# A change to a kernel

A Trainium2 kernel in raw Bass. Each change is traced through the code before it is run; then its result is given, and at the end why.

## The inputs

From the reference program:

~~~python
kernel_name = 'mk_gnn_preln_d4_gnn_r8_034a32'
~~~

The reference program's inputs, by name, type and shape:

~~~text
x: float32 [6250, 128]
src: int32 [100000]
dst: int32 [100000]
edge_attr_64: float32 [100000, 64]
edge_weight: float32 [100000]
edge_weight1: float32 [100000, 1]
L0_gnn_Wf1: float32 [1, 64]
L0_gnn_bf1: float32 [64]
L0_gnn_Wf2: float32 [64, 64]
L0_gnn_bf2: float32 [64]
L0_gnn_Wi1: float32 [128, 128]
L0_gnn_bi1: float32 [128]
L0_gnn_Wi2: float32 [128, 128]
L0_gnn_bi2: float32 [128]
L0_gnn_gamma: float32 [128]
L0_gnn_beta: float32 [128]
L0_gnn_mov_mean: float32 [128]
L0_gnn_mov_var: float32 [128]
L1_gnn_W: float32 [2, 128, 128]
L1_gnn_att_src: float32 [2, 128]
L1_gnn_att_dst: float32 [2, 128]
L1_gnn_bias: float32 [2, 128]
L1_gnn_gamma: float32 [2, 128]
L1_gnn_beta: float32 [2, 128]
L2_gnn_global_state: float32 [64]
L2_gnn_Wm1: float32 [128, 256]
L2_gnn_bm1: float32 [128]
L2_gnn_Wm2: float32 [128, 128]
L2_gnn_bm2: float32 [128]
L2_gnn_Wu1: float32 [128, 320]
L2_gnn_bu1: float32 [128]
L2_gnn_Wu2: float32 [128, 128]
L2_gnn_bu2: float32 [128]
L2_gnn_ln_g: float32 [128]
L2_gnn_ln_b: float32 [128]
L3_gnn_W: float32 [128, 128]
L3_gnn_att_src: float32 [8, 16]
L3_gnn_att_dst: float32 [8, 16]
L3_gnn_bias: float32 [128]
~~~

## The kernel

This version passes the check below. Parts that the changes do not touch are left out, as marked.

~~~python
from contextlib import ExitStack, contextmanager
import concourse.bass as bass
from concourse import mybir
F32 = mybir.dt.float32
I32 = mybir.dt.int32
BF16 = mybir.dt.bfloat16
ALU = mybir.AluOpType
ACT = mybir.ActivationFunctionType
AX = mybir.AxisListType
P = 128
N = 6250
E = 100000
D = 128
# ... lines 14 to 19 left out
NBP = GN * NG
# ... lines 21 to 23 left out
G = 8
MAX_TILES = (E + NODE_TILES * (P - 1)) // P
NT = -(-MAX_TILES // (2 * G)) * 2 * G
ITERS = NT // (2 * G)
SLOTS = NT * P
NTP = NT + G
DEEP = 4
ROUNDS = ITERS * 2 // DEEP
# ... lines 32 to 37 left out
AW = D + 8
MW = 132
# ... lines 40 to 45 left out
class Steps:
    def __init__(self, eng, sem, start=0):
        self.eng, self.sem, self.start, self.n = eng, sem, start, 0
    def then(self, ins):
        ins.then_inc(self.sem, 1)
        self.n += 1
        self.eng.wait_ge(self.sem, self.start + self.n)
def later(i):
    return not (isinstance(i, int) and i == 0)
def looped(eng, n, body):
    body(0, True)
    with eng.Fori(1, n) as i:
        body(i, False)
def gnn(nc, a, out):
    ctx = ExitStack()
    names = [0]
    def sem(name):
        names[0] += 1
        return nc.alloc_semaphore(name=f"{name}_{names[0]}")
    @contextmanager
    def stage_of_work():
        before = nc.snapshot_sems()
# ... lines 68 to 77 left out
    oh_d = dram("onehots", [NT // G, P, G * P])
    turned_d = dram("onehots_turned", [NT // G, P, G * P], BF16)
    tab_d = [dram(f"node_table{i}", [NBP * P, w]) for i, w in enumerate((D + 1, D + 1, D, D + 8))]
    with ctx:
# ... lines 82 to 88 left out
        src_ix = sb("src_ix", [P, NT + DEEP * G], I32)
        tile_of_d = sb("tile_of_d", [1, NTP], I32)
        acc_of_d = sb("acc_of_d", [1, NTP], I32)
        acc_of_s = sb("acc_of_s", [1, NTP], I32)
# ... lines 93 to 95 left out
        XI = sb("XI", [P, NBP, D])
# ... lines 97 to 139 left out
        def apply_norm(v, then, tiles, o, i):
            for b in tiles:
# ... lines 142 to 151 left out
        def setup():
# ... lines 153 to 194 left out
            acc_i = [acc_of_d, acc_of_s]
# ... lines 196 to 206 left out
            with stage_of_work():
                attr_in, meta_in, scattered = ([sem(f"{n}{h}") for h in range(2)] for n in ("attr_in", "meta_in", "scattered"))
                tick, cleared, root_asked, root_done, chunk_ready, chunk_steps, x_in, msgs_padded = (
                    sem(n) for n in ("tick", "cleared", "root_asked", "root_done", "chunk_ready", "chunk_steps", "x_in",
                                     "msgs_padded"))
                attr_v = a["edge_attr_64"].rearrange("(p c) w -> p c w", c=EC)
                nodes_in = sem("nodes_in")
                consts, pads, edges_in, weights_in, filled, steps_v, steps_p = (
                    sem("consts"), sem("pads"), sem("edges_in"), sem("weights_in"), sem("filled"),
                    sem("steps_v"), sem("steps_p"))
                loop_a, loop_b, loop_c, counts_ready, offs_in_psum = (
                    sem(n) for n in ("loop_a", "loop_b", "loop_c", "counts_ready", "offs_in_psum"))
                filt_ready, cos_ready, upto_ready, upto_turned, reached_ready, tiles_counted = (
                    sem(n) for n in ("filt_ready", "cos_ready", "upto_ready", "upto_turned", "reached_ready", "tiles_counted"))
                tanh_ready, tanh_used = ([sem(f"{n}{h}") for h in range(2)] for n in ("tanh_ready", "tanh_used"))
                masked_s, slots_s, heads_in, att_ready, filter_taken = (
                    sem(n) for n in ("masked_s", "slots_s", "heads_in", "att_ready", "filter_taken"))
                wT_ready, wT_copied, cvec_ready, steps_a = sem("wT_ready"), sem("wT_copied"), sem("cvec_ready"), sem("steps_a")
                x_zero, bnv, bns = sem("x_zero"), sem("bnv"), sem("bns")
                NW = len(vec) + len(mat) + 7 + 9
                with nc.Block() as block:
                    @block.sync
                    def _(sp):
# ... lines 230 to 262 left out
                        def body(i, first):
                            if not first:
                                pad_messages(i * part, part)
                            for h in range(2):
                                if not first:
# ... lines 268 to 270 left out
                        looped(sp, scatter_rounds, body)
# ... lines 272 to 276 left out
                    def _(pool):
# ... lines 278 to 286 left out
                        st.then(pool.memset(src_ix[:, NT:NT + DEEP * G], 0))
# ... lines 288 to 311 left out
                        def body(i, first):
                            for h in range(2):
# ... lines 314 to 316 left out
                                if not (first and h == 0):
# ... lines 318 to 320 left out
                        looped(pool, NB2 // 2, body)
# ... lines 322 to 334 left out
                    def _(pe):
                        pe.wait_ge(consts, 1)
                        def body(i, first, last=False):
                            for h in range(2):
                                pe.wait_ge(tanh_ready[h], i * 2 + 2)
                                for q in range(2):
                                    ins = nc.tensor.matmul(bank[6 + q][0:EP, 0:EC // 2], diag[h][0:EP, 0:EP],
                                                           th[h][:, q * (EC // 2):(q + 1) * (EC // 2)],
                                                           start=first and h == 0, stop=last and h == 1)
# ... lines 344 to 380 left out
                    def _(act):
                        st = Steps(act, steps_a)
                        act.wait_ge(filt_ready, 1)
                        def body(i, first):
                            for h in range(2):
                                if not first:
# ... lines 387 to 392 left out
                        looped(act, NF // 2, body)
# ... lines 394 to 406 left out
                        def rounds(lo, hi):
                            def body(i, first):
                                for h in range(2):
                                    if first:
# ... lines 411 to 435 left out
                    def _(dve):
# ... lines 437 to 448 left out
                        def count_round(i, first):
                            for h in range(2):
                                for q in range(2):
                                    if not first:
# ... lines 453 to 456 left out
                        looped(dve, NB2 // 2, count_round)
# ... lines 458 to 520 left out
                        looped(dve, NB2 // 2 // unroll,
                               lambda i, first: [slot_round(i * unroll + k, 0, loop_b, (i * unroll + k) * 12, True)
# ... lines 523 to 586 left out
        class Dense:
            def __init__(self, work, roots=0, on_pool=None):
                steps, pool_steps, pool_done, asked, done = (
                    sem(n) for n in ("dense_steps", "pool_steps", "pool_done", "asked", "done"))
# ... lines 591 to 619 left out
        def take_product(dve, v, then, g, prod, taken, cols, after):
            for q in range(2):
                dve.wait_ge(prod, 2 * g + q + 1)
                after(v, then, g * GN + 2 * q, product_psum(g, q, cols))
            dve.sem_inc(taken, 1)
        def node_product(srcs, ws, after, before=None, normed=None, cols=D, w2=None, bias=None, store=None,
                         behind=None):
            k = len(srcs)
            norm_done, ready, turned, turned_sb, in_hid, hid_ready, prod, taken, steps, stored = (
                sem(n) for n in ("norm_done", "ready", "turned", "turned_sb", "in_hid", "hid_ready", "prod", "taken", "steps", "stored"))
            turns = 2 if k == 1 else 1
            with nc.Block() as block:
                @block.vector
                def _(dve):
# ... lines 634 to 642 left out
                    for g in range(NG):
                        if g + 2 < NG:
                            prepare(g + 2)
                        take_product(dve, v, then, g, prod, taken, cols, after)
                if store:
                    @block.sync
                    def _(sp):
                        table, rows_out, words = store
                        for g in range(NG):
                            sp.wait_ge(taken, g + 1)
                            sp.dma_start(table[g * GN * P:(g + 1) * GN * P, :].rearrange("(b p) w -> p b w", p=P),
# ... lines 654 to 662 left out
                def _(pe):
                    def turn(g):
                        if before:
                            pe.wait_ge(ready, g + 1)
                        elif normed:
                            pe.wait_ge(norm_done, g + 1)
                        for n in range(k):
                            if g >= turns:
                                pe.wait_ge(turned_sb, (g - turns) * k + n + 1)
                            buf = n if k > 1 else g % 2
                            for j in range(GN):
                                ins = nc.tensor.transpose(bank[buf][:, j * P:j * P + P], srcs[n][:, g * GN + j, 0:D], ident[:, :])
                            ins.then_inc(turned, 1)
                    def first(g):
                        pe.wait_ge(turned_sb, g * k + k)
                        if g:
                            pe.wait_ge(hid_ready, g)
# ... lines 680 to 683 left out
                    def last(g):
                        if w2 is None:
                            pe.wait_ge(turned_sb, g * k + k)
                        else:
                            pe.wait_ge(hid_ready, g + 1)
                        if g >= 2:
                            pe.wait_ge(taken, g - 1)
                        for j in range(GN):
# ... lines 692 to 697 left out
                            if j % 2:
                                ins.then_inc(prod, 1)
                    turn(0)
                    for g in range(NG):
                        if w2 is not None:
                            first(g)
                        if g + 1 < NG:
                            turn(g + 1)
                        last(g)
                @block.scalar
                def _(act):
                    def copy(g):
                        for n in range(k):
                            act.wait_ge(turned, g * k + n + 1)
                            if g >= turns:
                                if w2 is None:
                                    act.wait_ge(prod, 2 * (g - turns) + 2)
# ... lines 715 to 722 left out
                    for g in range(NG):
                        if normed and g + 2 < NG:
                            normed(g + 2).then_inc(norm_done, 1)
                        if w2 is not None:
                            act.wait_ge(in_hid, g + 1)
                            if g:
                                act.wait_ge(prod, 2 * g)
                            nc.scalar.activation(hid[:, :], bank[2][:, :], ACT.Relu, bias=bias[:, 0:1]).then_inc(hid_ready, 1)
                        if g + 1 < NG:
                            copy(g + 1)
        def softplus_product(src, w1, bias, w2, before, after):
            flat = [t[:, :, :].rearrange("p b f -> p (b f)") for t in (XI, Y)]
            words = GN * P
            ready, turned, turned_sb, in_hid, z_out, absolute, exps, logs, halves, prod, taken, steps = (
                sem(n) for n in ("ready", "turned", "turned_sb", "in_hid", "z_out", "absolute", "exps", "logs", "halves",
                                 "prod", "taken", "steps"))
            half_groups = (0, NG // 2, NG)
            half = [slice(half_groups[n] * words, half_groups[n + 1] * words) for n in range(2)]
            with nc.Block() as block:
                @block.vector
                def _(dve):
# ... lines 744 to 761 left out
                    for g in range(NG):
                        take_product(dve, v, then, g, prod, taken, D, after)
                @block.tensor
                def _(pe):
                    def turn(g):
                        pe.wait_ge(ready, g + 1)
                        if g >= 2:
                            pe.wait_ge(turned_sb, g - 1)
                        for j in range(GN):
                            ins = nc.tensor.transpose(bank[g % 2][:, j * P:j * P + P], src[:, g * GN + j, 0:D], ident[:, :])
                        ins.then_inc(turned, 1)
                    turn(0)
                    for g in range(NG):
                        if g + 1 < NG:
                            turn(g + 1)
# ... lines 777 to 781 left out
                    for g in range(NG):
# ... lines 783 to 785 left out
                        for j in range(GN):
# ... lines 787 to 789 left out
                            if j % 2:
                                ins.then_inc(prod, 1)
                @block.scalar
                def _(act):
                    def copy(g):
                        act.wait_ge(turned, g + 1)
# ... lines 796 to 814 left out
        HALVES = ROUNDS * DEEP
        Yflat = Y[:, :, :].rearrange("p b f -> p (b f)")
        oh = [Yflat[:, q * G * P:(q + 1) * G * P] for q in range(DEEP)]
        ohT = [oh[2 + h] for h in range(2)]
        ixr = [sb(f"ixr{q}", [P, G], I32) for q in range(DEEP)]
        ring = rows + [Yflat[:, 4 * G * P + h * G * AW:4 * G * P + (h + 1) * G * AW].rearrange("p (j w) -> p j w", j=G)
                       for h in range(DEEP - 2)]
        z = [sb(f"z{h}", [P, G, 8]) for h in range(2)]
        adc = sb("adc", [P, NBP * 48], BF16)
        turned_buf = sb("turned_buf", [P, DEEP * G * P // 2])
        words = G * P // 2
        ohbT = [turned_buf[:, q * words:(q + 1) * words].bitcast(BF16) for q in range(DEEP)]
        attrT = [turned_buf[0:EA, h * G * P:(h + 1) * G * P] for h in range(2)]
        pk = sb("pk", [P, G, 16])
        poolt, spt = sem("pool_tick"), sem("sync_tick")
# ... lines 830 to 832 left out
        def onehot(h, loc):
            return nc.vector.tensor_tensor(tiles_of_half(oh[h]), iota_row[:, :].unsqueeze(1).to_broadcast([P, G, P]),
                                           loc.to_broadcast([P, G, P]), ALU.is_equal)
        sums = [ACC[:, :, :].rearrange("p b w -> p (b w)"), Hflat]
        def node_tiles(engine, tiles, n):
            return nc.values_load_multi_w_load_instructions(
                tiles[0:1, bass.ds(n * G, G)], engines=[engine], min_val=0,
                max_val=(NODE_TILES - 1) * (AW if tiles is not tile_of_d else 1),
                skip_runtime_bounds_check_because="setup cuts them at NODE_TILES - 1")[1]
        def known(n, least):
# ... lines 843 to 872 stand in the diff
                nc.vector.tensor_tensor(acc, acc, places.at(q, j, w), ALU.add).then_inc(added, 1)
        def ahead(h):
            return (1, 0) if h == 0 else (0, 1)
# ... lines 876 to 883 stand in the diff
            with nc.Block() as block:
                @block.sync
                def _(sp):
                    def keep_onehots(i, h):
                        sp.wait_ge(oh_ready, 2 * i + h + 1)
                        sp.sem_inc(spt, 1)
                        sp.dma_start(oh_d[bass.ds(2 * i + h, 1)].rearrange("k p w -> (k p) w"), oh[h]) \
                            .then_inc(oh_out[h], 16)
                        sp.wait_ge(narrowed, 4 * i + 2 * h + 2)
# ... lines 893 to 895 left out
                    def body(i, first):
                        for h in range(2):
                            if not first:
# ... lines 899 to 904 left out
                            elif not first:
                                keep_onehots(i - 1, 1)
                    looped(sp, ITERS, body)
                    keep_onehots(ITERS - 1, 1)
                    for h in range(2):
                        sp.wait_ge(oh_out[h], 16 * ITERS)
                        sp.wait_ge(turned_out[h], 16 * ITERS)
                @block.vector
                def _(dve):
                    def prepare(i, h):
                        t = i * 2 * G + h * G
                        dve.wait_ge(rec_in[h], i * 16 + 16)
# ... lines 917 to 923 stand in the diff
                        t = i * 2 * G + h * G
                        if later(i):
                            dve.wait_ge(sent[h], i * (16 * G))
                        nc.vector.tensor_copy(rows[h][:, :, D:D + 1], fields[:, bass.ds(t, G), R_SLOC - EA:R_SLOC - EA + 1]) \
                            .then_inc(scaled[h], 1)
# ... lines 929 to 936 stand in the diff
                                                    ALU.mult).then_inc(scaled[h], 1)
                        dve.wait_ge(scaled[h], i * 4 + 4)
                        dve.sem_inc(psum_free, 1)
                    for h in range(2):
                        nc.vector.memset(rows[h][:, :, D:D + 8], 0.0).then_inc(cleared, 1)
                    nc.vector.memset(one1[:, :], 1.0)
# ... lines 943 to 958 left out
                @block.tensor
                def _(pe):
                    def turn(i, h):
                        pe.wait_ge(oh_ready, 2 * i + h + 1)
                        if later(i) or h:
                            pe.wait_ge(narrowed, i * 4 + 2 * h)
# ... lines 965 to 972 stand in the diff
                            pe.wait_ge(psum_free, i * 2 + h)
                        for j in range(G):
                            if j % 4 == 0:
                                pe.wait_ge(ohT_ready, i * 4 + 2 * h + j // 4 + 1)
# ... lines 977 to 985 stand in the diff
                            if not (last and h == 1):
                                turn(i + step, nh)
                            pick(i, h)
                    body(0, False)
                    with pe.Fori(1, ITERS - 1) as i:
                        body(i, False)
                    body(ITERS - 1, True)
                @block.scalar
                def _(act):
# ... lines 995 to 1005 stand in the diff
                @block.gpsimd
                def _(pool):
                    with pool.Fori(0, ITERS) as i:
                        for h in range(2):
                            pool.wait_ge(scaled[h], i * 4 + 4)
                            pool.sem_inc(poolt, 1)
# ... lines 1012 to 1017 left out
        def layer0_src_pass():
            deep, oh_deep = 8, 4
            msg_in, apart, distance, oh_ready = ([sem(f"{n}{q}") for q in range(deep)] for n in
                                                 ("msg_in", "apart", "distance", "oh_ready"))
            summed, added, odd_cleared = sem("summed"), sem("added"), sem("odd_cleared")
            msg_v = msg_d.rearrange("(k p j) w -> k p (j w)", p=P, j=G)
            places = [XI[:, :, :].rearrange("p b f -> p (b f)"), edge_buf[:, :]]
            sent_msgs = [t[:, q * G * MW:(q + 1) * G * MW] for t in places for q in range(t.shape[1] // (G * MW))][0:deep]
            by_tile = [m.rearrange("p (j w) -> p j w", w=MW) for m in sent_msgs]
            onehots = [oh[q % oh_deep] for q in range(deep)]
            rounds = HALVES // deep
            with nc.Block() as block:
                @block.sync
                def _(sp):
                    def body(i, first):
# ... lines 1033 to 1039 stand in the diff
                    looped(sp, rounds, body)
                @block.gpsimd
                def _(pool):
                    def body(i, first):
# ... lines 1044 to 1050 stand in the diff
                            nc.gpsimd.tensor_tensor(tiles_of_half(onehots[q]), iota_row[:, :].unsqueeze(1).to_broadcast([P, G, P]),
                                                    by_tile[q][:, :, D:D + 1].to_broadcast([P, G, P]), ALU.subtract) \
                                .then_inc(apart[q], 1)
                    looped(pool, rounds, body)
                @block.scalar
                def _(act):
                    def body(i, first):
                        for q in range(deep):
                            act.wait_ge(apart[q], i + 1)
                            nc.scalar.activation(onehots[q], onehots[q], ACT.Abs, bias=zero1[:, :]).then_inc(distance[q], 1)
                            act.wait_ge(distance[q], i + 1)
                            nc.scalar.activation(onehots[q], onehots[q], ACT.Relu, bias=one1[:, :], scale=-1.0) \
                                .then_inc(oh_ready[q], 1)
                    looped(act, rounds, body)
                @block.vector
                def _(dve):
# ... lines 1067 to 1073 stand in the diff
                    def body(i, first):
# ... lines 1075 to 1087 stand in the diff
            for j in range(G):
                pool.indirect_dma_start(ring[q][:, j, 0:w], None, table,
                                        bass.IndirectOffsetOnAxis(ap=ixr[q][:, j:j + 1], axis=0)).then_inc(rows_in[q], 16)
        a_dst, den = sb("a_dst", [P, NBP * 8]), sb("den", [P, NBP * 8])
        gmax, gmax_all = sb("gmax", [P, 8]), sb("gmax_all", [P, 8])
        def by_head(t, heads):
            return t[:, 0:NBP * heads].rearrange("p (b k) -> p b k", k=heads)
        def each_half(eng, body):
            for q in range(DEEP):
                body(0, q, q)
            with eng.Fori(1, ROUNDS - 1) as r:
                for q in range(DEEP):
                    body(r, q, r * DEEP + q)
            for q in range(DEEP):
                body(ROUNDS - 1, q, (ROUNDS - 1) * DEEP + q)
        def exists(n):
            return not isinstance(n, int) or n < HALVES
        def gat_pass(table, heads, meanwhile):
# ... lines 1106 to 1111 left out
            maxed, reduced, asked, exped, parts_ready, sums_cleared = (
                sem(n) for n in ("maxed", "reduced", "asked", "exped", "parts_ready", "sums_cleared"))
# ... lines 1114 to 1124 left out
                then(v.tensor_copy(parts[:, :, 0, :], adc3))
                then(v.tensor_tensor(rest, adc3, parts[:, :, 0, :], ALU.subtract))
                then(v.tensor_copy(parts[:, :, 1, :], rest))
                then(v.tensor_tensor(rest, rest, parts[:, :, 1, :], ALU.subtract))
                then(v.tensor_copy(parts[:, :, 2, :], rest))
                dve.sem_inc(parts_ready, 1)
            def picks(q):
# ... lines 1132 to 1139 stand in the diff
                    def load(r, q, n):
# ... lines 1141 to 1151 stand in the diff
                @block.gpsimd
                def _(pool):
# ... lines 1154 to 1160 stand in the diff
                    then = Steps(dve, node_steps).then
                    bounds_and_parts(dve, nc.vector, then)
                    dve.wait_ge(exped, 1)
                    meanwhile(nc.vector, then)
# ... lines 1165 to 1171 stand in the diff
                        ps = pk[:, :, 0:2 * heads]
                        st = Steps(dve, zst, n * 4)
                        st.then(nc.vector.tensor_reduce(ps, picks(q).rearrange("p (j t k) -> p j k t", j=G, t=3),
                                                        AX.X, ALU.add))
                        st.then(nc.vector.tensor_tensor(zz, ring[q][:, :, D:w], ps[:, :, 0:heads], ALU.add))
                        st.then(nc.vector.scalar_tensor_tensor(zz, zz, SLOPE, zz, ALU.mult, ALU.max))
# ... lines 1178 to 1184 stand in the diff
                            nc.vector.tensor_tensor(ring[q][:, :, 0:D].rearrange(split, c=c),
                                                    ring[q][:, :, 0:D].rearrange(split, c=c),
# ... lines 1187 to 1193 stand in the diff
                        copy_index(0, q, ix_ready)
                    nc.scalar.copy(ACC[:, :, :], zero1[:, :].unsqueeze(2).to_broadcast([P, NBP, AW])).then_inc(sums_cleared, 1)
                    act.wait_ge(asked, 1)
                    nc.scalar.activation(ps_self, ps_self, ACT.Exp, bias=zero1[:, :]).then_inc(exped, 1)
                    def half(r, q, n):
                        act.wait_ge(logits, n + 1)
                        nc.scalar.activation(ring[q][:, :, D:w], z[q % 2][:, :, 0:heads], ACT.Exp, bias=zero1[:, :]) \
                            .then_inc(probs, 1)
                        if heads == 1:
                            act.wait_ge(probs, n + 1)
                            for j in range(G):
                                ins = nc.scalar.activation(ring[q][:, j, 0:D], ring[q][:, j, 0:D], ACT.Copy,
                                                           scale=ring[q][:, j, D:D + 1])
                            ins.then_inc(msg_ready, 1)
                        copy_index(r + 1, q, ix_ready)
                    each_half(act, half)
                @block.tensor
                def _(pe):
# ... lines 1212 to 1234 stand in the diff
            rows_in, ix_ready, ones_in, oh_in = ([sem(f"{n}{q}") for q in range(DEEP)] for n in
# ... lines 1236 to 1260 stand in the diff
                @block.vector
# ... lines 1262 to 1287 stand in the diff
                    copy_attr(0, 0)
                    copy_attr(1, 1)
                    def half(r, q, n):
                        act.wait_ge(added_rows, n * 2 + 2)
                        nc.scalar.activation(ring[q][:, :, 0:D], ring[q][:, :, 0:D], ACT.Relu, bias=zero1[:, :]) \
                            .then_inc(hid_ready, 1)
                        copy_index(r + 1, q, ix_ready)
                        if exists(n + 2):
# ... lines 1296 to 1298 left out
                def _(pe):
                    for q in range(DEEP):
                        pe.wait_ge(ones_in[q], 1)
                    def turn_attr(r, q, n):
                        h = q % 2
                        pe.wait_ge(rec_in[h], r * 32 + q // 2 * 16 + 16)
                        if known(n, 1):
                            pe.wait_ge(at_ready, n * 2)
                        pe.sem_inc(pe_tick, 1)
# ... lines 1308 to 1315 stand in the diff
                        for j in range(G):
                            if j % 4 == 0:
# ... lines 1318 to 1336 stand in the diff
            cols = D + 2 * heads
            def after(v, then, b, rows_psum):
                at = slice(b, b + 2)
                v.tensor_copy(H[:, at, 0:D + heads], rows_psum[:, :, 0:D + heads])
                then(v.tensor_copy(ad[:, at, :], rows_psum[:, :, D + heads:cols]))
            def behind(g):
                for t, row_vec in addends:
                    nc.gpsimd.tensor_tensor(t[:, group(g), :], t[:, group(g), :], columns(row_vec, GN), ALU.add)
            node_product([XI], [wx[l]], after, before, normed, cols=cols, store=(table, H, D + heads), behind=behind)
# ... lines 1346 to 1355 left out
        def rows_of_nodes(v, then, tiles, heads):
            n = tiles.stop - tiles.start
            acc4 = ACC[:, tiles, 0:D].rearrange("p b (k c) -> p b k c", k=heads)
            then(v.tensor_tensor(ACC[:, tiles, 0:D], ACC[:, tiles, 0:D], H[:, tiles, 0:D], ALU.add))
            then(v.tensor_tensor(acc4, acc4, by_head(den, heads)[:, tiles, :].unsqueeze(3)
# ... lines 1361 to 1367 left out
        def norm_into_x(t, gamma):
            norm_done, steps, asked, done = (sem(n) for n in ("norm_done", "steps", "asked", "done"))
# ... lines 1370 to 1410 left out
        for l in range(2):
            with stage_of_work():
# ... lines 1413 to 1419 left out
                weights_in_den = sem("weights_in_den")
                cut = NBP - 20
                assert cut % 2 == 0
                def pool1(pool, v, then):
                    tiles = slice(cut, NBP)
                    then(v.tensor_tensor(ACC[:, tiles, 0:D], ACC[:, tiles, 0:D], H[:, tiles, 0:D], ALU.add))
                    pool.wait_ge(weights_in_den, 1)
                    then(v.tensor_tensor(ACC[:, tiles, 0:D], ACC[:, tiles, 0:D],
                                         by_head(den, 1)[:, tiles, :].to_broadcast([P, NBP - cut, D]), ALU.mult))
                    then(v.tensor_tensor(Y[:, tiles, :], ACC[:, tiles, 0:D], XI[:, tiles, :], ALU.add))
# ... lines 1430 to 1481 left out
        with stage_of_work():
            gat_product(2, 8, tab_d[3], [(X, vec["L3_gnn_bias"][0])], relu_norm_x)
            gat_pass(tab_d[3], 8, lambda v, then: self_loops(v, then, 8))
            den_ready, written, steps, pool_steps = (sem(n) for n in ("den_ready", "written", "steps", "pool_steps"))
            parts = [slice(n * GN * 3, (n + 1) * GN * 3) for n in range(3)] + [slice(GN * 9, NBP)]
            part_ready = [sem(f"part_ready{n}") for n in range(4)]
# ... lines 1488 to 1491 left out
            with nc.Block() as block:
# ... lines 1493 to 1504 left out
                def _(sp):
                    for n, tiles in enumerate(parts):
                        whole = min(tiles.stop, FULL)
                        sp.wait_ge(part_ready[n], 1)
                        sp.dma_start(out[tiles.start * P:whole * P, :].rearrange("(b p) f -> p b f", p=P),
                                     X[:, tiles.start:whole, :]).then_inc(written, 16)
# ... lines 1511 to 1529 left out
~~~

## The check

Each version is built for the chip and then run in the instruction-level simulator with its race detector on. The run must end, and the outputs must be finite and agree with the reference within bounds. A version can fail by a data race, a semaphore race, a deadlock, NaN or inf, wrong values, a read of memory that it has not written, or a refusal by the build. The simulator fills memory that was never written with NaN and refuses most reads of bytes that still belong to an earlier tile. The race detector takes semaphore waits and drains, with what follows from them, as order. Queue order serves between TensorE's matmuls and transposes, except in the row-tile case below; on another engine it does not order a compute instruction's write after an earlier compute instruction's read, whatever the distance. It also counts as data races, when nothing orders them, two engines on one PSUM bank and 32-partition quadrant, reads included; two matmuls from different row tiles of one tiling mode into one bank and quadrant; and two Pool instructions in which different Q7 cores both read or both write the same 16 partitions, the cores being counted from each operand's start partition. A wait on an engine's compute instruction covers its earlier compute instructions. Most reads of SBUF or PSUM bytes last written under another tensor's name are refused, padding included.

## Change 1, to the kernel above

~~~diff
--- before.py
+++ after.py
@@ -843,30 +843,22 @@
             return not isinstance(n, int) or n >= least
         class Places:
             def __init__(self, sets, per_bank):
-                self.sets, self.per_bank, self.signals = sets, per_bank, -(-G // per_bank)
+                self.sets, self.per_bank, self.banks = sets, per_bank, -(-G // per_bank)
             def at(self, q, j, w):
-                b = 8 - self.sets * self.signals + q % self.sets * self.signals + j // self.per_bank
+                b = 8 - self.sets * self.banks + q % self.sets * self.banks + j // self.per_bank
                 return bank[b][:, j % self.per_bank * AW:j % self.per_bank * AW + w]
-            def first_of_bank(self, j):
-                return j % self.per_bank == 0
-            def last_of_bank(self, j):
-                return min(j // self.per_bank * self.per_bank + self.per_bank, G) - 1
         two_sets, one_set = Places(2, 3), Places(1, 2)
-        def sum_tiles(pe, n, q, places, onehots, messages, w, summed, added, midway=None):
+        def sum_tiles(pe, n, q, places, onehots, messages, w, added):
+            if known(n, places.sets):
+                pe.wait_ge(added, (n - places.sets + 1) * G)
             for j in range(G):
-                if j == G // 2 and midway:
-                    midway()
-                if places.first_of_bank(j) and known(n, places.sets):
-                    pe.wait_ge(added, (n - places.sets) * G + places.last_of_bank(j) + 1)
                 ins = nc.tensor.matmul(places.at(q, j, w), tiles_of_half(onehots)[:, j, :], messages[:, j, 0:w],
                                        start=True, stop=True)
-                if places.last_of_bank(j) == j:
-                    ins.then_inc(summed, 1)
-        def add_sums(dve, n, q, places, tiles, w, summed, added):
+            return ins
+        def add_sums(dve, n, q, places, tiles, w, summed, signals, added):
             at = node_tiles(mybir.EngineType.DVE, tiles, n)
+            dve.wait_ge(summed, signals)
             for j in range(G):
-                if places.first_of_bank(j):
-                    dve.wait_ge(summed, n * places.signals + j // places.per_bank + 1)
                 acc = sums[j % 2][:, bass.ds(at[j], w)]
                 if j >= 2 or known(n, 1):
                     dve.wait_ge(added, n * G + j - 1)
@@ -876,8 +868,8 @@
         def layer0_dst_pass():
             rec_in, scaled, sent, kept, oh_out, turned_out = (
                 [sem(f"{n}{h}") for h in range(2)] for n in ("rec_in", "scaled", "sent", "kept", "oh_out", "turned_out"))
-            oh_ready, turned, ohT_ready, narrowed, picked, psum_free = (
-                sem(n) for n in ("oh_ready", "turned", "ohT_ready", "narrowed", "picked", "psum_free"))
+            oh_ready, pe_done, ohT_ready, narrowed, psum_free = (
+                sem(n) for n in ("oh_ready", "pe_done", "ohT_ready", "narrowed", "psum_free"))
             cleared = sem("cleared")
             fields = XI[:, :, :].rearrange("p b f -> p (b f)")[:, 0:NT * 5].rearrange("p (t k) -> p t k", k=5)
             rec_v = rec_d.rearrange("(k p j) w -> k p (j w)", p=P, j=G)
@@ -917,7 +909,7 @@
                         nc.vector.tensor_copy(fields[:, bass.ds(t, G), :], recs[h][:, :, EA:EA + 5]).then_inc(kept[h], 1)
                         dve.wait_ge(kept[h], i + 1)
                         if later(i):
-                            dve.wait_ge(turned, i * 4 + 2 * h - 2)
+                            dve.wait_ge(pe_done, i * 2 + h - 1)
                             dve.wait_ge(oh_out[h], i * 16)
                         onehot(h, fields[:, bass.ds(t, G), 0:1]).then_inc(oh_ready, 1)
                     def finish(i, h):
@@ -929,8 +921,8 @@
                         nc.vector.tensor_copy(ixr[h][:, :].unsqueeze(2),
                                               fields[:, bass.ds(t, G), R_POS - EA:R_POS - EA + 1]) \
                             .then_inc(scaled[h], 1)
+                        dve.wait_ge(pe_done, i * 2 + h + 2)
                         for n in range(2):
-                            dve.wait_ge(picked, i * 4 + 2 * h + n + 1)
                             nc.vector.tensor_tensor(rows[h][:, 4 * n:4 * n + 4, 0:D],
                                                     bank[2 + n][:, :].rearrange("p (j f) -> p j f", f=D),
                                                     fields[:, bass.ds(t + 4 * n, 4), R_W - EA:R_W - EA + 1].to_broadcast([P, 4, D]),
@@ -965,8 +957,7 @@
                         for j in range(G):
                             ins = nc.tensor.transpose(bank[j // 4][:, (j % 4) * P:(j % 4) * P + P],
                                                       tiles_of_half(oh[h])[:, j, :], ident[:, :])
-                            if j % 4 == 3:
-                                ins.then_inc(turned, 1)
+                        return ins
                     def pick(i, h):
                         at = node_tiles(mybir.EngineType.PE, tile_of_d, 2 * i + h)
                         if later(i) or h:
@@ -977,9 +968,8 @@
                             ins = nc.tensor.matmul(bank[2 + j // 4][:, (j % 4) * P:(j % 4) * P + P],
                                                    ohT[h][:, j * P:j * P + P], Hflat[:, bass.ds(at[j] * AW, D)],
                                                    start=True, stop=True)
-                            if j % 4 == 3:
-                                ins.then_inc(picked, 1)
-                    turn(0, 0)
+                        ins.then_inc(pe_done, 1)
+                    turn(0, 0).then_inc(pe_done, 1)
                     def body(i, last):
                         for h in range(2):
                             nh, step = ahead(h)
@@ -995,11 +985,10 @@
                     nc.scalar.copy(ACC[:, :, :], zero1[:, :].unsqueeze(2).to_broadcast([P, NBP, AW]))
                     def copy_turned(i, h):
                         if later(i):
-                            act.wait_ge(picked, i * 4 + 2 * h - 2)
                             act.wait_ge(turned_out[h], i * 16)
+                        act.wait_ge(pe_done, i * 2 + h + 1)
                         for n in range(2):
                             at = slice(n * 512, n * 512 + 512)
-                            act.wait_ge(turned, i * 4 + 2 * h + n + 1)
                             nc.scalar.copy(ohT[h][:, at], bank[n][:, :]).then_inc(ohT_ready, 1)
                             nc.scalar.copy(ohbT[h][:, at], bank[n][:, :]).then_inc(narrowed, 1)
                     looped(act, ITERS, lambda i, first: [copy_turned(i, h) for h in range(2)])
@@ -1033,7 +1022,7 @@
                         for q in range(deep):
                             n = i * deep + q
                             if not first:
-                                sp.wait_ge(summed, (n - deep + 1) * two_sets.signals)
+                                sp.wait_ge(summed, n - deep + 1)
                                 sp.sem_inc(spt, 1)
                             sp.dma_start(sent_msgs[q], msg_v[bass.ds(n, 1)].rearrange("k p w -> (k p) w")) \
                                 .then_inc(msg_in[q], 16)
@@ -1044,7 +1033,7 @@
                         for q in range(deep):
                             n = i * deep + q
                             if known(n, oh_deep):
-                                pool.wait_ge(summed, (n - oh_deep + 1) * two_sets.signals)
+                                pool.wait_ge(summed, n - oh_deep + 1)
                                 pool.sem_inc(poolt, 1)
                             pool.wait_ge(msg_in[q], i * 16 + 16)
                             pool.sem_inc(poolt, 1)
@@ -1067,7 +1056,7 @@
                     nc.vector.memset(H[:, :, :], 0.0).then_inc(odd_cleared, 1)
                     dve.wait_ge(odd_cleared, 1)
                     looped(dve, rounds, lambda i, first: [
-                        add_sums(dve, i * deep + q, q, two_sets, acc_of_s, D, summed, added)
+                        add_sums(dve, i * deep + q, q, two_sets, acc_of_s, D, summed, i * deep + q + 1, added)
                         for q in range(deep)])
                 @block.tensor
                 def _(pe):
@@ -1075,13 +1064,13 @@
                         for q in range(deep):
                             n = i * deep + q
                             pe.wait_ge(oh_ready[q], i + 1)
-                            sum_tiles(pe, n, q, two_sets, onehots[q], by_tile[q], D, summed, added)
+                            sum_tiles(pe, n, q, two_sets, onehots[q], by_tile[q], D, added).then_inc(summed, 1)
                     looped(pe, rounds, body)
         def copy_index(r, q, ix_ready):
             nc.scalar.copy(ixr[q][:, :], src_ix[:, bass.ds((r * DEEP + q) * G, G)]).then_inc(ix_ready[q], 1)
-        def gather_rows(pool, r, q, first, table, w, places, summed, ix_ready, rows_in):
+        def gather_rows(pool, r, q, first, table, w, summed, signals, ix_ready, rows_in):
             if not first:
-                pool.wait_ge(summed, (r * DEEP + q - DEEP + 1) * places.signals)
+                pool.wait_ge(summed, r * DEEP + q - DEEP + signals)
                 pool.sem_inc(poolt, 1)
             pool.wait_ge(ix_ready[q], r + 1)
             pool.sem_inc(poolt, 1)
@@ -1132,8 +1121,8 @@
                 return bank[q % 2][:, 0:G * 6 * heads]
             rows_in, ix_ready, oh_in, turned_in = ([sem(f"{n}{q}") for q in range(DEEP)] for n in
                                                    ("rows_in", "ix_ready", "oh_in", "turned_in"))
-            picked, logits, probs, weighed, msg_ready, zst, summed, added, node_steps = (
-                sem(n) for n in ("picked", "logits", "probs", "weighed", "msg_ready", "zst", "summed", "added", "node_steps"))
+            pe_done, logits, probs, msg_ready, zst, added, node_steps = (
+                sem(n) for n in ("pe_done", "logits", "probs", "msg_ready", "zst", "added", "node_steps"))
             with nc.Block() as block:
                 @block.sync
                 def _(sp):
@@ -1141,11 +1130,11 @@
                         if isinstance(n, int) and n == 2:
                             sp.wait_ge(parts_ready, 1)
                         if known(n, DEEP):
-                            sp.wait_ge(picked, n - DEEP + 1)
+                            sp.wait_ge(pe_done, n - DEEP + 1)
                             sp.sem_inc(spt, 1)
                         sp.dma_start(ohbT[q], turned_d[bass.ds(n, 1)].rearrange("k p w -> (k p) w")).then_inc(turned_in[q], 16)
                         if known(n, DEEP):
-                            sp.wait_ge(summed, (n - DEEP + 1) * two_sets.signals)
+                            sp.wait_ge(pe_done, n - DEEP + 2)
                             sp.sem_inc(spt, 1)
                         sp.dma_start(oh[q], oh_d[bass.ds(n, 1)].rearrange("k p w -> (k p) w")).then_inc(oh_in[q], 16)
                     each_half(sp, load)
@@ -1154,7 +1143,7 @@
                     pool.wait_ge(maxed, 1)
                     pool.partition_all_reduce(gmax_all[:, 0:heads], gmax[:, 0:heads], P, bass.bass_isa.ReduceOp.max) \
                         .then_inc(reduced, 1)
-                    looped(pool, ROUNDS, lambda r, first: [gather_rows(pool, r, q, first, table, w, two_sets, summed, ix_ready, rows_in)
+                    looped(pool, ROUNDS, lambda r, first: [gather_rows(pool, r, q, first, table, w, pe_done, 2, ix_ready, rows_in)
                                                            for q in range(DEEP)])
                 @block.vector
                 def _(dve):
@@ -1165,7 +1154,8 @@
                     dve.wait_ge(sums_cleared, 1)
                     def half(r, q, n):
                         dve.wait_ge(rows_in[q], r * (16 * G) + 16 * G)
-                        dve.wait_ge(picked, n + 1)
+                        if not known(n, 1):
+                            dve.wait_ge(pe_done, 1)
                         if known(n, 2):
                             dve.wait_ge(probs, n - 1)
                         zz = z[q % 2][:, :, 0:heads]
@@ -1178,7 +1168,7 @@
                         st.then(nc.vector.tensor_tensor(zz, zz, ps[:, :, heads:2 * heads], ALU.subtract))
                         nc.vector.tensor_scalar(zz, zz, 0.0, None, ALU.min).then_inc(logits, 1)
                         if known(n, 1):
-                            add_sums(dve, n - 1, q - 1, two_sets, acc_of_d, w, summed, added)
+                            add_sums(dve, n - 1, q - 1, two_sets, acc_of_d, w, pe_done, n + 1, added)
                         if heads > 1:
                             dve.wait_ge(probs, n + 1)
                             split = "p j (k c) -> p j k c"
@@ -1187,7 +1177,7 @@
                                                     ring[q][:, :, D:w].unsqueeze(3).to_broadcast([P, G, heads, c]),
                                                     ALU.mult).then_inc(msg_ready, 1)
                     each_half(dve, half)
-                    add_sums(dve, HALVES - 1, DEEP - 1, two_sets, acc_of_d, w, summed, added)
+                    add_sums(dve, HALVES - 1, DEEP - 1, two_sets, acc_of_d, w, pe_done, HALVES + 1, added)
                 @block.scalar
                 def _(act):
                     for q in range(DEEP):
@@ -1212,23 +1202,21 @@
                     def pick(r, q, n):
                         at = node_tiles(mybir.EngineType.PE, tile_of_d, n)
                         pe.wait_ge(turned_in[q], r * 16 + 16)
-                        if known(n, 2):
-                            pe.wait_ge(logits, n - 1)
                         for j in range(G):
                             ins = nc.tensor.matmul(picks(q)[:, j * 6 * heads:(j + 1) * 6 * heads],
                                                    ohbT[q][:, j * P:j * P + P], adc[:, bass.ds(at[j] * (6 * heads), 6 * heads)],
                                                    start=True, stop=True)
-                        ins.then_inc(picked, 1)
+                        return ins
                     pe.wait_ge(parts_ready, 1)
                     pick(0, 0, 0)
-                    pick(0, 1, 1)
+                    pick(0, 1, 1).then_inc(pe_done, 1)
                     def half(r, q, n):
-                        def pick_ahead():
-                            if exists(n + 2):
-                                pick(r + (q + 2) // DEEP, (q + 2) % DEEP, n + 2)
+                        pe.wait_ge(logits, n + 1)
+                        if exists(n + 2):
+                            pick(r + (q + 2) // DEEP, (q + 2) % DEEP, n + 2)
                         pe.wait_ge(oh_in[q], r * 16 + 16)
                         pe.wait_ge(msg_ready, n + 1)
-                        sum_tiles(pe, n, q, two_sets, oh[q], ring[q], w, summed, added, midway=pick_ahead)
+                        sum_tiles(pe, n, q, two_sets, oh[q], ring[q], w, added).then_inc(pe_done, 1)
                     each_half(pe, half)
         def mlp_pass(table, meanwhile):
             w = D + 1
@@ -1236,25 +1224,25 @@
                                                  ("rows_in", "ix_ready", "ones_in", "oh_in"))
             rec_in = [sem(f"rec_in{h}") for h in range(2)]
             pe_tick, node_steps = sem("pe_tick"), sem("node_steps")
-            turned, at_ready, prod, added_rows, hid_ready, summed, added = (
-                sem(n) for n in ("turned", "at_ready", "prod", "added_rows", "hid_ready", "summed", "added"))
+            first_turn, edge_done, at_ready, added_rows, hid_ready, summed, added = (
+                sem(n) for n in ("first_turn", "edge_done", "at_ready", "added_rows", "hid_ready", "summed", "added"))
             rec_v = rec_d.rearrange("(k p j) w -> k p (j w)", p=P, j=G)
             with nc.Block() as block:
                 @block.gpsimd
                 def _(pool):
-                    looped(pool, ROUNDS, lambda r, first: [gather_rows(pool, r, q, first, table, D, one_set, summed, ix_ready, rows_in)
+                    looped(pool, ROUNDS, lambda r, first: [gather_rows(pool, r, q, first, table, D, summed, 1, ix_ready, rows_in)
                                                            for q in range(DEEP)])
                 @block.sync
                 def _(sp):
                     def load(r, q, n):
                         h = q % 2
                         if known(n, 2):
-                            sp.wait_ge(turned, n * 2 - 2)
+                            sp.wait_ge(edge_done, n - 2 if known(n, 4) else 1)
                             sp.sem_inc(spt, 1)
                         sp.dma_start(recs[h][:, :, :].rearrange("p j w -> p (j w)"),
                                      rec_v[bass.ds(n, 1)].rearrange("k p w -> (k p) w")).then_inc(rec_in[h], 16)
                         if known(n, DEEP):
-                            sp.wait_ge(summed, (n - DEEP + 1) * one_set.signals)
+                            sp.wait_ge(summed, n - DEEP + 1)
                             sp.sem_inc(spt, 1)
                         sp.dma_start(oh[q], oh_d[bass.ds(n, 1)].rearrange("k p w -> (k p) w")).then_inc(oh_in[q], 16)
                     each_half(sp, load)
@@ -1262,26 +1250,27 @@
                 def _(dve):
                     def half(r, q, n):
                         dve.wait_ge(rows_in[q], r * (16 * G) + 16 * G)
+                        dve.wait_ge(edge_done, n + 1)
                         for k in range(2):
-                            dve.wait_ge(prod, n * 2 + k + 1)
                             hv = ring[q][:, 4 * k:4 * k + 4, 0:D]
                             nc.vector.tensor_tensor(hv, hv, bank[2 + k][:, :].rearrange("p (j f) -> p j f", f=D),
                                                     ALU.add).then_inc(added_rows, 1)
                         if known(n, 1):
-                            add_sums(dve, n - 1, q - 1, one_set, acc_of_d, w, summed, added)
+                            add_sums(dve, n - 1, q - 1, one_set, acc_of_d, w, summed, n, added)
                     for q in range(DEEP):
                         nc.vector.memset(ring[q][:, :, D:D + 8], 1.0).then_inc(ones_in[q], 1)
                         dve.wait_ge(ones_in[q], 1)
                     meanwhile(nc.vector, Steps(dve, node_steps).then)
                     each_half(dve, half)
-                    add_sums(dve, HALVES - 1, DEEP - 1, one_set, acc_of_d, w, summed, added)
+                    add_sums(dve, HALVES - 1, DEEP - 1, one_set, acc_of_d, w, summed, HALVES, added)
                 @block.scalar
                 def _(act):
                     def copy_attr(n, q):
-                        if known(n, 2):
-                            act.wait_ge(prod, n * 2 - 2)
+                        if known(n, 1):
+                            act.wait_ge(edge_done, n)
+                        else:
+                            act.wait_ge(first_turn, 1)
                         for k in range(2):
-                            act.wait_ge(turned, n * 2 + k + 1)
                             nc.scalar.copy(attrT[q % 2][:, k * 512:k * 512 + 512], bank[k][0:EA, :]).then_inc(at_ready, 1)
                     for q in range(DEEP):
                         copy_index(0, q, ix_ready)
@@ -1308,8 +1297,7 @@
                         for j in range(G):
                             ins = nc.tensor.transpose(bank[j // 4][0:EA, (j % 4) * P:(j % 4) * P + P],
                                                       recs[h][:, j, 0:EA], ident[:, :])
-                            if j % 4 == 3:
-                                ins.then_inc(turned, 1)
+                        return ins
                     def edge_part(q, n):
                         if known(n, 1):
                             pe.wait_ge(added_rows, n * 2)
@@ -1318,19 +1306,18 @@
                                 pe.wait_ge(at_ready, n * 2 + j // 4 + 1)
                             ins = nc.tensor.matmul(bank[2 + j // 4][:, (j % 4) * P:(j % 4) * P + P],
                                                    attrT[q % 2][:, j * P:j * P + P], wmbT[:, :], start=True, stop=True)
-                            if j % 4 == 3:
-                                ins.then_inc(prod, 1)
-                    turn_attr(0, 0, 0)
+                        return ins
+                    turn_attr(0, 0, 0).then_inc(first_turn, 1)
                     edge_part(0, 0)
-                    turn_attr(0, 1, 1)
+                    turn_attr(0, 1, 1).then_inc(edge_done, 1)
                     def half(r, q, n):
                         if exists(n + 2):
                             turn_attr(r + (q + 2) // DEEP, (q + 2) % DEEP, n + 2)
                         if exists(n + 1):
-                            edge_part(q + 1, n + 1)
+                            edge_part(q + 1, n + 1).then_inc(edge_done, 1)
                         pe.wait_ge(oh_in[q], r * 16 + 16)
                         pe.wait_ge(hid_ready, n + 1)
-                        sum_tiles(pe, n, q, one_set, oh[q], ring[q], w, summed, added)
+                        sum_tiles(pe, n, q, one_set, oh[q], ring[q], w, added).then_inc(summed, 1)
                     each_half(pe, half)
         def gat_product(l, heads, table, addends, normed, before=None):
             ad = by_head(a_dst, heads)
~~~

### Trace

1. The diff, hunk by hunk.
 - Helpers: `Places.signals` becomes `banks`. `sum_tiles` waits `added` once and returns its last matmul. `add_sums` waits once, on a count passed in.
 - `layer0_dst_pass`: `turned` and `picked` merge into `pe_done`. This touches banks 0-3, `oh`, `ohT`, `ohbT` and `rows`.
 - `layer0_src_pass`: `summed` counts 1 per half, which affects `sent_msgs`, `onehots` and banks 2-7.
 - `gather_rows`: takes a sem and an offset.
 - `gat_pass`: `picked` and `summed` merge into `pe_done`; the `midway` pick moves to the front of the half.
 - `mlp_pass`: `turned` and `prod` become `first_turn` and `edge_done`.

2. Helpers. `if known(n, places.sets): pe.wait_ge(added, (n - places.sets + 1) * G)`. Each half adds G=8 to `added`. With two_sets, n=2 waits 8, so half 0 is wholly added; n=9 waits 64, halves 0-7. With one_set, n=1 waits 8 and n=5 waits 40. The bank formula keeps its values: two_sets uses 2-4 and 5-7, one_set uses 4-7. q-1 = -1 gives -1 % 2 = 1, the odd set, which matches the odd previous half. The accumulator chain `added >= n*G + j - 1` is unchanged. All five `return ins` lines follow their loops, and all three `sum_tiles`, five `add_sums` and two `gather_rows` calls have the new argument counts.

3. `layer0_dst_pass`, counting n = 2i+h. PE issues turn(0)+1, then turn(n+1), pick(n)+1. After pick(n), `pe_done` = n+2. The Trainium skill's TensorE page states that MATMULs start and complete in program order, so `pe_done` >= n+1 covers turn(n) and pick(n-1).
 - ACT: `act.wait_ge(pe_done, i * 2 + h + 1)` is n+1. n=0: 1, turn(0). n=1: 2, pick(0), which follows turn(1). n=6: 7, pick(5) and turn(6). Is the removed `picked` wait for reusing `ohT[h]` still served? It needed pick(n-2); pick(n-1) is stronger.
 - DVE prepare: n-1 from n=2. n=2 waits 1, turn(0), the last PE reader of oh[0]. n=3 waits 2, turn(1). Enough.
 - DVE finish: n+2 is exactly pick(n), before banks 2 and 3 are read. pick(n+1) still waits `psum_free` n+1, given after `scaled` reaches i*4+4. Last n=2*ITERS-1 waits 2*ITERS+1, the exact total.

4. Does the later release of copy(n) close a cycle in that pass? copy(n) needs pick(n-1), which needs copy(n-1), `psum_free` n-1 (finish(n-2)) and turn(n) ahead of it. turn(n) needs narrowed 2n, copy(n-1), and prepare(n). prepare(n) needs pick(n-3) and the store of half n-2, which needs copy(n-2). Every chain leads back to an older half. The DVE caller lines are left out, but finish(n) already needed pick(n), queued behind turn(n+1), so its demand on their order has not grown. No cycle in the printed lines.

5. `layer0_src_pass`. The sum of half n brings `summed` to n+1. SP waits n-7 for half n: n=8 waits 1, sum(0). Pool waits n-3: n=4 waits 1, the last reader of that onehot slot. DVE waits n+1. PE sum(n) needs add(n-2), which needs sum(n-2). Closed.

6. `gat_pass` counts. pick(0), pick(1)+1; half n: logits n+1, pick(n+2), sum(n)+1. So sum(n) is done at n+2, and pick(m) at max(1, m).
 - SP for ohbT: n=4 waits 1, needing pick(0), covered. n=5 waits 2. n=9 waits 6, needing pick(5), done at 5.
 - SP for oh, n-2: n=4 waits 2, sum(0). Exact.
 - Pool: n-4+2, the same count, before ring[q] is overwritten.
 - DVE adds: add(n-1) waits n+1, sum(n-1). The tail waits HALVES+1, sum(HALVES-1), the exact total.

7. The riskiest deletion is `dve.wait_ge(picked, n + 1)`, leaving a wait only at n=0. Who orders the reduction of `picks(q)` after pick(n)? n=1: the wait for 1 covers pick(1), since the increment sits on it. n=2: half 1 ran `add_sums(..., n + 1, ...)`, waiting 2, and sum(0) follows pick(2). n=3: half 2 waited 3, sum(1), after pick(3). In general half n-1 waits n, and pick(n) precedes the increment to n. The unrolled-to-loop boundary at n=4 has half 3's wait for 4. The final halves issue no picks beyond the last, and their own were covered. Closed by the wait inside `add_sums`.

8. PSUM in gat: pick(n+2) overwrites bank n%2. `pe.wait_ge(logits, n + 1)` now stands unconditionally in the half, and the logits instruction follows the waited reduction that reads the bank. The adds read banks 2-7, with sum(n) held for add(n-2). Neither bank group has two engines at once.

9. Deadlock in gat? PE half n waits logits n+1. DVE gives it before add(n-1), needing rows, pick(n) and probs n-1. Rows of n need sum(n-4). add(n-1) needs sum(n-1), from PE half n-1, whose messages DVE (heads 8) or ACT (heads 1) made in half n-1. pick(n+2) needs SP's load n+2, which is behind load n+1's wait of n-1, sum(n-3). All backward. Closed.

10. `mlp_pass` counts. turn(0) gives `first_turn`; edge(0); turn(1) gives `edge_done` 1; half n: turn(n+2), edge(n+1) to n+2. Thus edge(n) is done at n+1, and turn(m) at m for m>=1.
 - SP: n=2 and n=3 wait 1, covering turn(0) and turn(1). n=4 waits 2, turn(2). n=7 waits 5, turn(5). The conditional is read as one argument.
 - ACT copy(n): n=0 `first_turn`; n=1 waits 1, turn(1); n=2 waits 2, turn(2) and edge(1), while attrT[0] needs only edge(0).
 - DVE: n+1, edge(n); n=0 waits 1, after edge(0). edge(n+1) waits added_rows 2n+2 before banks 2-3 are rewritten. turn(n) waits at_ready 2n before banks 0-1.
 - Adds: half n-1 waits n; the tail waits HALVES. Pool: n=4 waits 1, sum(0).

11. Deadlock in mlp? copy(n+2) needs edge(n+1), which needs copy(n+1) and added_rows of half n. ACT issues the Relu giving hid_ready n+1 before copy(n+2). turn(n+2) needs copy(n+1), issued in ACT half n-1, needing only edge(n). sum(n) needs add(n-1), in DVE half n after its row adds, on sum(n-1). At the start, copy(0) needs turn(0), edge(0) needs copy(0), turn(1) needs at_ready 2, copy(1) needs the resulting 1. No ring. Exactly three lines, ACT's copy_attr call in the half among them, are left out there; nothing printed makes them disagree.

12. Semaphore race? `pe_done`, `edge_done` and `summed` each rise from PE alone, on ordered matmuls or transposes, and final values are waited for. The dropped `weighed` has no use in the printed pass. No new buffer or operand appears. The riskiest access is DVE's read of `picks(q)` without its own wait, held by the preceding `add_sums` wait. The forecast is that the version passes with coarser signalling and less overlap.

Verdict before the run: it passes the check (chance of passing: 93 in 100).

### Result

The version passed the check. It also gave the right result on a Trainium2 chip.

## Why change 1 passed

A near version failed with a data race:

~~~text
RaceCondition: Single-core race (core 0)
WRITE(turned_buf_119) without proper synchronization with prior op READ(turned_buf_119) which is PE instruction #2872, but this WRITE is only synchronized with PE instructions through #2871. The current op is SDMA packets on HWDGE queue of SP (qSPDynamicHW) engines 0,1,2,3,4,5,6,7,8,9,10,11,12,13,14,15 (#558 on engine 0).
Prior Instruction I-7340 :  PE Matmult out=[dt.float32@bank0_set:[[512, 128], [1, 6]]] in=[dt.bfloat16@adc_118_set:R[PE_tmp_7338][[2496, 128], [1, 6]], dt.bfloat16@turned_buf_119_set:[[4096, 128], [1, 128]]] start_tensor_calc=True stop_tensor_calc=True tile_size=(128, 128) tile_position=(0, 0) 
[cut]
~~~

From that version to this one:

~~~diff
--- before.py
+++ after.py
@@ -1130,6 +1130,6 @@
                         if isinstance(n, int) and n == 2:
                             sp.wait_ge(parts_ready, 1)
-                        if known(n, DEEP + 2):
-                            sp.wait_ge(pe_done, n - DEEP)
+                        if known(n, DEEP):
+                            sp.wait_ge(pe_done, n - DEEP + 1)
                             sp.sem_inc(spt, 1)
                         sp.dma_start(ohbT[q], turned_d[bass.ds(n, 1)].rearrange("k p w -> (k p) w")).then_inc(turned_in[q], 16)
~~~

The place most easily broken is SP's reload of `ohbT[q]` in `gat_pass`, because `pe_done` starts irregularly. `pick(0, 0, 0)` raises nothing; `pick(0, 1, 1).then_inc(pe_done, 1)` gives 1 for picks 0 and 1 together, and half n then brings it to n+2. So pick(m) is covered at max(1, m). Load n overwrites the buffer of pick(n-4). `sp.wait_ge(pe_done, n - DEEP + 1)` asks 1 at n=4, 2 at n=5 and 6 at n=9, always enough.

The near version had `sp.wait_ge(pe_done, n - DEEP)`. In the loop n is not an int, so `known` is true from n=4, and the wait there asks for 0, which holds at once. Nothing then orders the load after pick(0). From n=5 on that value would suffice, so only the first reuse is open. The message fits: an SP write of `turned_buf` against a PE read, a matmul with 6 output columns in bank 0, which is `picks(q)` for an even q and one head. The message does not name the half, but by the counts above only the first reuse is open, so it is one of pick(0), with the load for n=4. The deciding rule comes from the code's counts and the message: a wait must reach the increment that covers the reader.

The trace in hindsight. The forecast was right. Step 6 decided it: "n=4 waits 1, needing pick(0), covered" is the very count on which the near version fails. Step 12 ranked the `picks(q)` read as riskiest; step 7 closes that one correctly too.

Step 4 is false in "the store of half n-2, which needs copy(n-2)": `keep_onehots` issues the `oh_d` store that raises `oh_out[h]` after `oh_ready`, before its `narrowed` wait, so at most copy(n-3) stands ahead of it on SP. The edge is still backward.

Steps 4 and 11 rest partly on left-out caller lines on DVE and ACT; the passing run settles both deadlock doubts.

To carry over. When per-stage semaphores are merged into one count whose first increment covers two steps, recompute the wait for the first reuse of each buffer by hand, and check whether a loop's first trip ends up waiting for 0.
